# A change to a kernel

A Trainium2 kernel in Tile. Each change is traced through the code before it is run; then its result is given, and at the end why.

## The inputs

From the reference program:

~~~python
kernel_name = 'mk_adj_preln_d4_adj_128_4bd874'
~~~

The reference program's inputs, by name, type and shape:

~~~text
x: float32 [32, 512, 128]
adj: float32 [512, 512]
L0_gnn_W: float32 [2, 128, 128]
L0_gnn_e: float32 [1, 256]
L0_gnn_bias: float32 [128]
L1_gnn_Theta1: float32 [640, 128]
L1_gnn_bias: float32 [128]
L2_gnn_psi_w: float32 [128, 128]
L2_gnn_psi_b: float32 [128]
L2_gnn_phi1_w: float32 [256, 128]
L2_gnn_phi1_b: float32 [128]
L2_gnn_phi2_w: float32 [128, 128]
L2_gnn_phi2_b: float32 [128]
L3_gnn_q: float32 [128, 128]
L3_gnn_k: float32 [128, 128]
L3_gnn_v: float32 [128, 128]
~~~

## The kernel

This version passes the check below. Parts that the changes do not touch are left out, as marked.

~~~python
import math
from contextlib import ExitStack
import concourse.bass as bass
import concourse.tile as tile
from concourse import mybir
from concourse.masks import make_identity
from concourse._compat import with_exitstack
F32 = mybir.dt.float32
F16 = mybir.dt.float16
BF16 = mybir.dt.bfloat16
AF = mybir.ActivationFunctionType
OP = mybir.AluOpType
AX = mybir.AxisListType
P = 128
QR = 32
NQR = P // QR
# ... lines 17 to 39 left out
):
    nc = tc.nc
    B, N, D = x.shape
    NT = N // P
    NE = e_l0.shape[1]
    NK = NE // P
    NQ = B // 2
    const = ctx.enter_context(tc.tile_pool(name="const", bufs=1))
# ... lines 48 to 50 left out
    work = ctx.enter_context(tc.tile_pool(name="work", bufs=4))
    bounce = ctx.enter_context(tc.tile_pool(name="bounce", bufs=4, space=bass.MemoryType.DRAM))
    def bank(name):
        return psum.tile([P, 512], F32, tag="bank", name=name)
    def tiles(ap):
        return ap.rearrange("p (t f) -> p t f", f=D)
    def blk(t):
        return slice(t * P, (t + 1) * P)
    def square_tile(name):
        return const.tile([P, NT, N], F32, tag="square", name=name, bufs=4)
# ... lines 61 to 68 left out
    adj_s = square_tile("adj_s")
# ... lines 70 to 72 left out
    xq, xt = [], []
# ... lines 74 to 77 left out
    for _ in range(NQ // 4):
# ... lines 79 to 90 left out
    def spread(w, n):
        return w[:, None, :].to_broadcast([P, n, D])
    load_x(0)
    load_x(1)
    w0 = const.tile([P, 2, D], F32, name="w0")
    nc.sync.dma_start(w0, w_l0.rearrange("o f g -> f o g"))
    ecol = const.tile([P, NK], F32, name="ecol")
    nc.sync.dma_start(ecol, e_l0.rearrange("o (k p) -> p (o k)", p=P))
    elast = const.tile([P, 1], F32, name="elast")
    nc.sync.dma_start(elast, bass.AP(tensor=e_l0.tensor, offset=e_l0.offset + NE - 1, ap=[[0, P], [1, 1]]))
# ... lines 101 to 107 left out
    th = load_rows(theta, "th")
    b1 = load_bcast(bias_l1, "b1")
# ... lines 110 to 112 left out
    phi1b = const.tile([P, 1], F32, name="phi1b")
# ... lines 114 to 117 left out
    last = ctx.enter_context(tc.tile_pool(name="last", bufs=1))
    prep_scope = ExitStack()
    prep = prep_scope.enter_context(tc.tile_pool(name="prep", bufs=1))
    by_source = tc.manual_schedule(engines={mybir.EngineType.PE, mybir.EngineType.DVE,
                                            mybir.EngineType.Activation, mybir.EngineType.Pool})
    by_source.__enter__()
    cols = prep.tile([P, N], F16, name="cols")
    nc.gpsimd.iota(cols, pattern=[[1, N]], base=0, channel_multiplier=0,
                   allow_small_or_imprecise_dtypes=True)
    rows = prep.tile([P, NT], F32, name="rows")
    nc.gpsimd.iota(rows, pattern=[[P, NT]], base=0, channel_multiplier=1,
# ... lines 129 to 136 stand in the diff
    minus_half = const.tile([P, NT, 2], F32, name="minus_half")
    nc.vector.memset(minus_half, -0.5)
    zero = const.tile([P, 1], F32, name="zero")
    nc.vector.memset(zero, 0.0)
    ones = const.tile([P, P], F32, name="ones")
    nc.vector.memset(ones, 1.0)
    upto = prep.tile([P, NT, N], F16, name="upto")
    for t in range(NT):
        nc.vector.tensor_scalar(upto[:, t, :], cols, rows[:, t : t + 1], None, OP.is_ge)
    shift, scale = {}, {}
    def ln_stats(q):
        for _ in stats_steps(q):
            pass
    def stats_steps(q, powers=False):
        st = stats.tile([P, NT, 2, 3], F32, tag="bn", name=f"bn_{q}", bufs=4)
        for k in range(NT):
            b, t = divmod(2 * k, NT)
            nc.vector.bn_stats(st[:, k].rearrange("p e s -> p (e s)"),
                               xt[q][:, b, t : t + 2, :].rearrange("p t f -> p f t"))
            yield
        sd = stats.tile([P, NT, 2], F32, tag="sd", name=f"sd_{q}", bufs=4)
        rs = stats.tile([P, NT, 2], F32, tag="rs", name=f"rs_{q}")
        sh = stats.tile([P, NT, 2], F32, tag="sh", name=f"sh_{q}")
        if powers:
            nc.gpsimd.tensor_scalar(sd, st[:, :, :, 2], 1.0 / D, EPS, OP.mult, OP.add)
            nc.gpsimd.tensor_tensor(rs, sd, minus_half, OP.pow)
            nc.gpsimd.tensor_mul(sh, st[:, :, :, 1], rs)
            nc.gpsimd.tensor_scalar(sh, sh, -1.0, None, OP.mult)
        else:
            nc.scalar.activation(sd, st[:, :, :, 2], AF.Sqrt, bias=eps, scale=1.0 / D)
            yield
# ... lines 168 to 173 left out
    def normed_tile(q):
        return work.tile([P, 2, NT, D], F32, tag="h", name=f"h_{q}", bufs=3)
# ... lines 176 to 182 left out
    def normed(q):
        h = normed_tile(q)
        for _ in normed_steps(q, h):
            pass
        return h
    def feature_major(name):
        return work.tile([P, NQR, 2, P], F32, tag="hT", name=name, bufs=4)
    def pe_steps(h, name, hT, copy=nc.scalar.copy):
        ps = [bank(f"p_{name}_{b}") for b in range(2)]
        for b in range(2):
            for t in range(NT):
                nc.tensor.transpose(ps[b][:, blk(t)], h[:, b, t, :], ident)
        yield
        for b, p in enumerate(ps):
            copy(hT[:, :, b, :].rearrange("p b (a c) -> p b a c", c=QR), crossed(p))
    def transposed(h, name):
        done = {}
        for _ in turn_steps(h, name, done):
            pass
        return done[name]
    def turn_steps(h, name, done):
        hb = late.tile([P, NQR, 2, NT, QR], F32, tag="hb", name=f"hb_{name}", bufs=2)
        for b in range(2):
            nc.vector.transpose(hb[:, :, b].rearrange("p j t r -> p t j r"),
                                h[:, b].rearrange("p t (j c) -> p t j c", c=QR))
            yield
        d = bounce.tile([NQR, QR, NQR, 2 * P], F32, tag="d", name=f"d_{name}")
        for i in range(NQR):
            nc.sync.dma_start(d[:, :, i, :].rearrange("j c e -> c j e"),
                              hb[i * QR : (i + 1) * QR].rearrange("c j b t r -> c j (b t r)"))
        hT = feature_major(name)
        nc.sync.dma_start(hT.rearrange("p i b n -> p (i b n)"), d.rearrange("j c i e -> (j c) (i e)"))
        done[name] = hT
    H = N // 2
    sums = {}
# ... lines 218 to 224 stand in the diff
                              (a21, OP.subtract, a11, a21), (s4, OP.subtract, a12, s2)):
            tc.keep_in_program_order(eng.tensor_tensor(out, p, q, op))
            yield
# ... lines 228 to 234 stand in the diff
                                             (a21, a21, 0, 0, True), (s4, s2, 2, 0, True)):
            for k in range(2):
                b = pt[bank_of + k][:, half * H : half * H + H]
                if out is s1:
                    nc.vector.tensor_add(out[:, k], b, p[:, k])
                elif first:
                    nc.vector.tensor_sub(out[:, k], b, p[:, k])
                else:
                    nc.vector.tensor_sub(out[:, k], p[:, k], b)
    def right_blocks(half, name, engs):
        right = {}
        for _ in right_steps(half, name, engs, right):
            pass
        return right
# ... lines 249 to 259 stand in the diff
            engs[i].tensor_sub(t[i], p, q)
            yield
    ORDER = ((1, "a", True), (6, "c", True), (5, "d", True), (7, "c", False), (2, "a", False),
             (4, "c", False), (3, "d", False))
    def products(name, form, left, right, evict):
        banks = {}
        for k, g, first in ORDER:
            if first:
                banks[g] = bank(f"p_{name}_{g}")
            form(banks[g], left[k], right[k], first)
            evict(k, banks[g])
            yield
    def by_feature(p, a, b, first):
        for k in range(2):
            nc.tensor.matmul(p[:, :H], b[:, k, :], a[:, k, :], start=(first and k == 0),
                             stop=(k == 1), skip_group_check=True)
    def by_token(p, a, b, first):
        for i in range(2):
            for k in range(2):
                nc.tensor.matmul(p[:, i * 2 * D : (i + 1) * 2 * D], a[:, k, blk(i)], b[:, k],
                                 start=(first and i == 0 and k == 0), stop=(k == 1),
# ... lines 281 to 287 stand in the diff
                nc.scalar.copy(m1[0], p)
            elif k == 6:
                nc.vector.tensor_add(m1[1], p, m1[0])
            elif k == 7:
                nc.vector.tensor_add(m1[2], p, m1[0])
            elif k == 5:
                return
            elif k == 2:
                nc.scalar.copy(dst[:, 0, :H], p)
            elif k == 4:
                nc.vector.tensor_add(dst[:, 0, H:], p, m1[0])
            elif k == 3:
                nc.vector.tensor_add(dst[:, 1, :H], p, m1[1])
        def evict2(k, p):
            evict(k, p)
            if k == 5:
                held.append(p)
            if k == 7:
                nc.vector.tensor_add(dst[:, 1, H:], held[0][:, :H], m1[2])
        held = []
        return products(name, by_feature, left, right, evict2)
    def at(hT, b):
        return lambda t: hT[:, t, b, :]
    def columns(xT):
        return lambda t: xT[:, blk(t)]
    def projected(name, *terms):
        p = bank(name)
        for t in range(NT):
            for i, (hT, w) in enumerate(terms):
                nc.tensor.matmul(p[:, blk(t)], hT(t), w, start=(i == 0),
                                 stop=(i == len(terms) - 1))
        return tiles(p)
    def quad_tile(name):
        return work.tile([P, 2, 2 * N + 2 * NT], F32, tag="quad", name=name, bufs=2)
    def bias(r):
        x11 = xq[r][:, :, 0, 0:2, :]
        nc.gpsimd.tensor_add(x11, x11, b0[:, None, None, :].to_broadcast([P, 2, 2, D]))
    g, rights = {}, {}
    def project_steps(q, hT, copy=nc.scalar.copy):
        r, w = divmod(q, 2)
        if w == 0:
            if r % 3 == 2:
                g[r] = square_tile(f"g_{r}").rearrange("p t (b w f) -> p t b w f", b=2, w=2)
            else:
                t = quad_tile(f"g_{r}").rearrange("p w e -> p (w e)")[:, : 4 * N]
                g[r] = t.rearrange("p (t b w f) -> p t b w f", t=NT, b=2, w=2)
        pg = [projected(f"p_g_{q}_{b}", (at(hT, b), w0[:, 1, :])) for b in range(2)]
        yield
        for b in range(2):
            copy(g[r][:, :, b, w, :], pg[b])
    def right_of(r):
        rights[r] = {}
        return right_steps(lambda J, b: g[r][:, 2 * J : 2 * J + 2, b], f"g_{r}", [nc.gpsimd] * 4, rights[r])
    def go(steps, n=99):
        for _ in range(n):
            if next(steps, steps) is steps:
                return
    def transpose_rows(banks, src, t):
# ... lines 346 to 361 stand in the diff
        nc.vector.tensor_scalar(m[:, t, :], adj_s[:, t, :], 0.0, None, OP.is_gt, OP.add,
                                accum_out=rc[:, t : t + 1])
    rch = prep.tile([P, NT], F16, name="rch")
    nc.vector.tensor_copy(rch, rc)
# ... lines 366 to 378 stand in the diff
            nc.tensor.matmul(pi[:, t : t + 1], upto[:, s, blk(t)], rch[:, s : s + 1],
                             start=(s == 0), stop=(s == t))
    pc = bank("p_count")
    for t in range(NT):
        nc.tensor.matmul(pc, rch[:, t : t + 1].to_broadcast([P, P]), upto[:, t, :],
                         start=(t == 0), stop=(t == NT - 1))
    incl = prep.tile([P, NT], F32, name="incl")
    nc.vector.tensor_copy(incl, pi[:, :NT])
    before = prep.tile([P, NT], F32, name="before")
# ... lines 388 to 401 stand in the diff
            nc.tensor.matmul(pg[kk], of_row[:, t, blk(kk)], m[:, t, :], start=(t == 0), stop=(t == NT - 1))
    for kk in range(NK):
# ... lines 404 to 410 stand in the diff
    at_col = prep.tile([P, NK, N], BF16, name="at_col")
    at_part = prep.tile([P, 3, NK, N], BF16, name="at_part")
    ecoln = prep.tile([P, NK], F32, name="ecoln")
    nc.gpsimd.tensor_scalar(ecoln, ecol, -1.0, None, OP.mult)
    parts = []
    for i in range(3):
        eh = prep.tile([P, NK], BF16, name=f"eh_{i}")
        nc.gpsimd.tensor_copy(eh, ecoln)
        part = prep.tile([P, NK], F32, name=f"part_{i}")
        nc.gpsimd.tensor_copy(part, eh)
        if i < 2:
# ... lines 422 to 434 stand in the diff
    for kk in range(NK):
        w = prep.tile([P, N], F32, tag="scan", name=f"scan_{kk}", bufs=1)
        nc.vector.tensor_tensor_scan(w, pg[kk], zero.to_broadcast([P, N]), bk[:, kk : kk + 1], OP.add, OP.add)
        s = prep.tile([P, N], F16, tag="scr", name=f"scr_c{kk}", bufs=2)
# ... lines 439 to 454 stand in the diff
    nc.tensor.transpose(p[:, blk(0)], qw, ident)
# ... lines 456 to 461 stand in the diff
        nc.vector.tensor_scalar(at_row[:, kk, :], cols, row_of[:, kk : kk + 1], None, OP.is_equal)
        nc.vector.tensor_scalar(at_col[:, kk, :], cols, col_of[:, kk : kk + 1], -1.0, OP.is_equal, OP.mult)
    for kk in range(NK):
        for i in range(3):
            nc.vector.tensor_scalar(at_part[:, i, kk, :], cols, col_of[:, kk : kk + 1],
                                    parts[i][:, kk : kk + 1], OP.is_equal, OP.mult)
    diag = prep.tile([P, NT, P], F32, name="diag")
    least = prep.tile([P, NT], F32, name="least")
    total = prep.tile([P, NT], F32, name="total")
    scores = {}
# ... lines 472 to 479 stand in the diff
                nc.tensor.matmul(pv, at_row[:, kk, blk(t)], at_part[:, i, kk, :], start=(kk == 0 and i == 0),
                                 stop=(kk == NK - 1 and i == 2))
# ... lines 482 to 493 stand in the diff
        own = split(att[:, t, :])[:, :, t, :]
        d = diag[:, t, :].rearrange("p (b c) -> p b c", c=QR)
        nc.gpsimd.tensor_mul(d, own, ident.rearrange("p (b c) -> p b c", c=QR))
        nc.gpsimd.tensor_sub(own, own, d)
    for t in range(NT):
        score_rows(t)
    next(turned[1])
    next(project[0])
    p_qk = bank("p_qk")
# ... lines 503 to 511 stand in the diff
    scaled_rows(NT - 1, us[-1])
    next(project[0], None)
    nc.scalar.copy(qk, p_qk[:, :D])
    pt = [bank(f"p_attT_{j}") for j in range(NT)]
    transpose_rows(pt, att, 0)
    next(project[1])
    transpose_rows(pt, att, 1)
    transpose_rows(pt, att, 2)
    transpose_rows(pt, att, 3)
    go(ln[2], NT + 1)
# ... lines 522 to 534 stand in the diff
    late = ctx.enter_context(tc.tile_pool(name="late", bufs=4))
# ... lines 536 to 542 stand in the diff
        else:
            nc.gpsimd.tensor_mul(split(s), src, split(scale))
        return s
    def loads(r):
        if r == NQ // 2 - 1:
            x_tile(last, 1)
# ... lines 549 to 558 stand in the diff
        go(normed_steps(q, h[q]))
    def turn(q):
        if q not in turning:
            turning[q] = turn_steps(h[q], f"hT0_{q}", hT)
# ... lines 563 to 590 stand in the diff
                nc.vector.tensor_add(u[1], pv, u[0])
            elif k == 5:
                held["d"] = pv
            elif k == 7:
                nc.vector.tensor_add(u[2], pv, u[0])
                nc.vector.tensor_add(u[2], held["d"], u[2])
            elif k == 2:
                diagonal(p, 0, 0, False)
                nc.vector.tensor_add(x_of(0, 0), of_pairs(pv), x_of(0, 0))
            elif k == 4:
                diagonal(p, 1, 0, False)
                nc.vector.tensor_add(x_of(1, 0), of_pairs(pv), x_of(1, 0))
            elif k == 3:
                diagonal(p, 0, 1, False)
                nc.vector.tensor_add(x_of(0, 1), of_pairs(pv), x_of(0, 1))
        def add(I, b, i):
            nc.gpsimd.tensor_add(x_of(I, b), x_of(I, b), of_pairs(u[i]))
        more = r + 1 < NQ // 2
        nothing = iter(())
        stats_a, stats_c = ahead.get(A + 5, nothing), ahead.get(C + 5, nothing)
        own_a, own_c = own.pop(A - 2, nothing), own.pop(C - 2, nothing)
# ... lines 612 to 645 stand in the diff
            if i == 0:
                if C + 2 < NQ:
                    go(turn(C + 2))
                if A + 4 < NQ:
                    normalise(A + 4)
                diagonal_of(r, 1)
                add(1, 0, 0)
            elif i == 1:
                add(0, 1, 1)
                if more:
                    go(projection(A + 2))
# ... lines 657 to 662 left out
            elif i == 3:
                add(1, 1, 2)
                if C + 4 < NQ:
                    normalise(C + 4)
                if r >= 3:
                    go(sums_ahead, 2)
            elif i == 4:
                if A + 4 < NQ:
                    go(turn(A + 4))
            elif i == 5:
                if more:
                    go(projection(C + 2))
                    go(right_of(r + 1))
                    diagonal_of(r + 1, 0)
                go(stats_c, NT + 1)
                go(own_c, NT)
            elif i == 6:
# ... lines 680 to 697 stand in the diff
        round0(NQ // 2 - 1)
# ... lines 699 to 729 stand in the diff
        if r not in values:
            values[r] = quad_tile(f"qkh_hv_{r}")
        return values[r][:, b]
    def layer2(q):
        h = normed(q)
        yield
        hT = transposed(h, f"hT2_{q}")
        yield
        yield
# ... lines 739 to 745 stand in the diff
        right = right_blocks(lambda J, b: feat[b][:, 2 * J : 2 * J + 2, :], f"feat_{q}", [nc.gpsimd] * 4)
# ... lines 747 to 754 stand in the diff
                xi = xt[q][:, b, i : i + 2, :]
                tc.keep_in_program_order(nc.gpsimd.tensor_add(xi, xi, spread(phi2b, 2)))
        yield
        h1T = msgT
        for b in range(2):
            ph = bank(f"p_phi1_{q}_{b}")
            nc.tensor.matmul(ph, phi1[:, 1, :], hT[:, :, b, :], start=True, stop=False)
            nc.tensor.matmul(ph, phi1[:, 0, :], msgT[:, b], start=False, stop=True)
            nc.scalar.activation(crossed(h1T[:, b]), split(ph), AF.Relu, bias=phi1b)
        yield
        for b in range(2):
            po = projected(f"p_l2_{q}_{b}", (columns(h1T[:, b]), phi2))
            nc.vector.tensor_add(xt[q][:, b], po, xt[q][:, b])
        ln_stats(q)
    def layer3(q):
        h = normed(q)
        yield
        hT = transposed(h, f"hT3_{q}")
        yield
        yield
        for b in range(2):
            pp = bank(f"p_qkh_{q}_{b}")
            nc.tensor.matmul(pp, qk, hT[:, :, b, :], start=True, stop=True)
            both = values_tile(q, b)
            qkh = both[:, :N]
            nc.vector.tensor_copy(crossed(qkh), split(pp))
            pv = projected(f"p_hv_{q}_{b}", (at(hT, b), vw))
            hv = both[:, N : N + NT * (D + 1)].rearrange("p (t f) -> p t f", f=D + 1)
            nc.vector.memset(hv[:, :, D : D + 1], 1.0)
            nc.vector.tensor_copy(hv[:, :, :D], pv)
            yield
            ex = square_tile(f"ex_{q}_{b}")
            for t in range(NT):
                ps = bank(f"p_score_{q}_{b}_{t}")
                nc.tensor.matmul(ps, hT[:, t, b, :], qkh, start=True, stop=True)
                nc.scalar.activation(ex[:, t, :], ps, AF.Tanh, scale=1.0 / (8.0 * math.sqrt(D)))
# ... lines 791 to 794 left out
            yield
            out_r = out[2 * q + b].rearrange("(t p) f -> p t f", p=P)
            rsum = stats.tile([P, NT], F32, tag="rsum", name=f"rsum_{q}_{b}", bufs=4)
            final = b == 1 and q == NQ - 1
            n = 1 if final else 2
            for i0 in range(0, NT, n):
                po = bank(f"p_av_{q}_{b}_{i0}").rearrange("p (i f) -> p i f", i=2)[:, :n]
                for i in range(n):
                    for t in range(NT):
                        nc.tensor.matmul(po[:, i, : D + 1], ex[:, t, blk(i0 + i)], hv[:, t, :],
                                         start=(t == 0), stop=(t == NT - 1))
                nc.vector.reciprocal(rsum[:, i0 : i0 + n], po[:, :, D])
                for i in range(n):
                    xi = xt[q][:, b, i0 + i, :]
                    nc.vector.scalar_tensor_tensor(xi, po[:, i, :D], rsum[:, i0 + i : i0 + i + 1], xi,
                                                   OP.mult, OP.add)
                if final:
                    nc.sync.dma_start(out_r[:, i0, :], xt[q][:, b, i0, :])
            if not final:
                nc.sync.dma_start(out_r, xt[q][:, b])
    adjTx = []
    def square():
        sq = square_tile("sq")
        load_crossed(sq, adj)
        adjTx.append(square_tile("adjTx"))
# ... lines 820 to 839 stand in the diff
    while waiting or active:
        if waiting:
            active += waiting.pop(0)
        if not waiting and len(active) == 2:
            active.reverse()
        active = [g for g in active if next(g, active) is not active]
_INS = [
    "x", "adj", "L0_gnn_W", "L0_gnn_e", "L0_gnn_bias", "L1_gnn_Theta1", "L1_gnn_bias",
    "L2_gnn_psi_w", "L2_gnn_psi_b", "L2_gnn_phi1_w", "L2_gnn_phi1_b", "L2_gnn_phi2_w",
    "L2_gnn_phi2_b", "L3_gnn_q", "L3_gnn_k", "L3_gnn_v",
]
_OUTS = [((32, 512, 128), "float32")]
def kernel(**inputs):
# ... lines 853 to 855 left out
    from concourse import mybir as _mybir
    from concourse.bass_utils import run_bass_kernel_spmd as _run
    nc = _bacc.Bacc("TRN2", target_bir_lowering=False, num_devices=1)
    arrays, args = {}, []
    for name in _INS:
        a = _np.ascontiguousarray(inputs[name])
        arrays[f"in_{name}_dram"] = a
        args.append(nc.dram_tensor(f"in_{name}_dram", a.shape, _mybir.dt.from_np(a.dtype), kind="ExternalInput").ap())
    for i, (shape, dtype) in enumerate(_OUTS):
        dt = _mybir.dt.from_np(_np.dtype(dtype))
        args.append(nc.dram_tensor(f"out_{i}_dram", shape, dt, kind="ExternalOutput").ap())
# ... lines 867 to 871 left out
~~~

## The check

Each version is built for the chip and then run in the instruction-level simulator with its race detector on. The run must end, and the outputs must be finite and agree with the reference within bounds. A version can fail by a data race, a semaphore race, a deadlock, NaN or inf, wrong values, a read of memory that it has not written, or a refusal by the build. The simulator fills memory that was never written with NaN and refuses most reads of bytes that still belong to an earlier tile. Tile gives a tile its slot at its first write; tiles of one tag take their slots in the order in which the code first writes them, while other ready work may be reordered; a deadlock over slots is found when the kernel is built. The race detector takes semaphore waits and drains, with what follows from them, as order. Queue order serves between TensorE's matmuls and transposes, except in the row-tile case below; on another engine it does not order a compute instruction's write after an earlier compute instruction's read, whatever the distance. It also counts as data races, when nothing orders them, two engines on one PSUM bank and 32-partition quadrant, reads included; two matmuls from different row tiles of one tiling mode into one bank and quadrant; and two Pool instructions in which different Q7 cores both read or both write the same 16 partitions, the cores being counted from each operand's start partition. A wait on an engine's compute instruction covers its earlier compute instructions. Most reads of SBUF or PSUM bytes last written under another tensor's name are refused, padding included.

## Change 1, to the kernel above

~~~diff
--- before.py
+++ after.py
@@ -129,8 +129,6 @@
                    allow_small_or_imprecise_dtypes=True)
     ident = const.tile([P, P], F32, name="ident")
     make_identity(nc, ident)
-    identh = prep.tile([P, P], BF16, name="identh")
-    nc.gpsimd.tensor_copy(identh, ident)
     eps = const.tile([P, 1], F32, name="eps")
     nc.vector.memset(eps, EPS)
     nc.scalar.activation(prep.tile([P, 1], F32, name="powers"), eps, AF.Exp)
@@ -218,7 +216,7 @@
     def sum_steps(mat, name, eng=nc.gpsimd):
         a11, a12 = mat[:, 0:2, 0:H], mat[:, 2:4, 0:H]
         a21, a22 = mat[:, 0:2, H:N], mat[:, 2:4, H:N]
-        extra = const.tile([P, 3, 2, H], F32, tag="sums", name=f"sums_{name}", bufs=3)
+        extra = const.tile([P, 3, 2, H], F32, tag="sums", name=f"sums_{name}", bufs=2)
         s1, s2, s4 = extra[:, 0], extra[:, 1], extra[:, 2]
         sums[name] = {1: a11, 2: a12, 3: s4, 4: a22, 5: s1, 6: s2, 7: a21}
         for out, op, p, q in ((s1, OP.add, a21, a22), (s2, OP.subtract, s1, a11),
@@ -228,7 +226,7 @@
     def att_sums():
         a11, a12 = attT[:, 0:2, 0:H], attT[:, 2:4, 0:H]
         a21, a22 = attT[:, 0:2, H:N], attT[:, 2:4, H:N]
-        extra = const.tile([P, 3, 2, H], F32, tag="sums", name="sums_att", bufs=3)
+        extra = const.tile([P, 3, 2, H], F32, tag="sums", name="sums_att", bufs=2)
         s1, s2, s4 = extra[:, 0], extra[:, 1], extra[:, 2]
         sums["att"] = {1: a11, 2: a12, 3: s4, 4: a22, 5: s1, 6: s2, 7: a21}
         for out, p, bank_of, half, first in ((s1, a21, 2, 1, False), (s2, s1, 0, 0, False),
@@ -249,11 +247,11 @@
     def right_steps(half, name, engs, right):
         b11, b12, b21, b22 = half(0, 0), half(0, 1), half(1, 0), half(1, 1)
         if len(b11.shape) == 4:
-            t = [work.tile([P, 2, 2, D], F32, tag="rt", name=f"rt_{name}_{i}", bufs=4) for i in range(4)]
+            t = [work.tile([P, 2, 2, D], F32, tag="rt", name=f"rt_{name}_{i}", bufs=6) for i in range(4)]
         else:
             t = []
             for i in range(2):
-                two = work.tile([P, 2, 2, D], F32, tag="rt", name=f"rt_{name}_{i}", bufs=4)
+                two = work.tile([P, 2, 2, D], F32, tag="rt", name=f"rt_{name}_{i}", bufs=6)
                 t += [two[:, 0], two[:, 1]]
         right.update({1: b11, 2: b21, 3: b22, 4: t[3], 5: t[0], 6: t[1], 7: t[2]})
         for i, (p, q) in enumerate(((b12, b11), (b22, t[0]), (b22, b12), (b21, t[1]))):
@@ -281,7 +279,8 @@
                                  skip_group_check=True)
     def u_tile(name):
         return work.tile([P, 2, H], F32, tag="u", name=f"u_{name}", bufs=3)
-    def mixed(name, left, right, dst, m1):
+    def mixed(name, left, right, dst):
+        m1 = dst[:, 0, H:], dst[:, 1, :H], dst[:, 1, H:]
         def evict(k, p):
             p = p[:, :H]
             if k == 1:
@@ -346,16 +345,6 @@
         for j in range(NT):
             nc.tensor.transpose(banks[j][:, blk(t)], src[:, t, blk(j)], ident)
     adjT = last.tile([P, NT, N], F32, tag="x", name="adjT")
-    cheb = square_tile("cheb")
-    def cheb_rows(i):
-        p = bank(f"p_cheb_{i}")
-        for t in range(NT):
-            if t == 2:
-                yield
-            nc.tensor.matmul(p, adjT[:, t, blk(i)], adj_s[:, t, :], start=(t == 0), stop=(t == NT - 1))
-        yield
-        nc.scalar.mul(cheb[:, i, :], p, 2.0)
-        nc.gpsimd.tensor_sub(cheb[:, i, blk(i)], cheb[:, i, blk(i)], ident)
     m = prep.tile([P, NT, N], BF16, name="m")
     rc = prep.tile([P, NT], F32, name="rc")
     for t in range(NT):
@@ -366,13 +355,6 @@
     att = square_tile("att")
     for t in range(NT):
         nc.gpsimd.tensor_scalar(att[:, t, :], m[:, t, :], -1.0, -NEG, OP.add, OP.mult)
-    pt = [bank(f"p_adjT_{j}") for j in range(NT)]
-    for t in range(NT):
-        transpose_rows(pt, adj_s, t)
-    for j in range(NT):
-        nc.scalar.copy(adjT[:, j, :], pt[j])
-    adjT_d = bounce.tile([N, N], F32, tag="adjT", name="adjT_d", bufs=1)
-    nc.sync.dma_start(adjT_d.rearrange("(t p) w -> p t w", p=P), adjT)
     pi = bank("p_incl")
     for t in range(NT):
         for s in range(t + 1):
@@ -388,14 +370,12 @@
     nc.vector.tensor_sub(before, incl, rc)
     befh = prep.tile([P, NT], BF16, name="befh")
     nc.vector.tensor_scalar(befh, before, float(NE), None, OP.min)
-    pieces = [cheb_rows(i) for i in range(NT)]
-    next(pieces[0])
     of_row = prep.tile([P, NT, NE], BF16, name="of_row")
     pb = bank("p_before")
     pg = [bank(f"p_row_{kk}") for kk in range(NK)]
     for t in range(NT):
-        s = prep.tile([P, NE], F16, tag="lt", name=f"lt_{t}", bufs=2)
-        nc.vector.tensor_scalar(s, cols[:, :NE], incl[:, t : t + 1], None, OP.is_lt)
+        s = prep.tile([P, NE], F16, tag="lt", name=f"lt_{t}", bufs=4)
+        nc.gpsimd.tensor_scalar(s, cols[:, :NE], incl[:, t : t + 1], None, OP.is_lt)
         nc.vector.scalar_tensor_tensor(of_row[:, t, :], cols[:, :NE], before[:, t : t + 1], s,
                                        OP.is_ge, OP.mult)
         for kk in range(NK):
@@ -404,7 +384,13 @@
         for t in range(NT):
             nc.tensor.matmul(pb[:, kk : kk + 1], of_row[:, t, blk(kk)], befh[:, t : t + 1],
                              start=(t == 0), stop=(t == NT - 1))
-    next(pieces[0])
+    pt = [bank(f"p_adjT_{j}") for j in range(NT)]
+    for t in range(NT):
+        transpose_rows(pt, adj_s, t)
+    for j in range(NT):
+        nc.scalar.copy(adjT[:, j, :], pt[j])
+    adjT_d = bounce.tile([N, N], F32, tag="adjT", name="adjT_d", bufs=1)
+    nc.sync.dma_start(adjT_d.rearrange("(t p) w -> p t w", p=P), adjT)
     row_of = prep.tile([P, NK], F32, name="row_of")
     col_of = prep.tile([P, NK], F32, name="col_of")
     at_row = prep.tile([P, NK, N], BF16, name="at_row")
@@ -422,13 +408,19 @@
             nc.gpsimd.tensor_sub(ecoln, ecoln, part)
         parts.append(part)
     elastn = prep.tile([P, 1], F32, name="elastn")
-    nc.vector.tensor_scalar(elastn, elast, -1.0, None, OP.mult)
+    nc.gpsimd.tensor_scalar(elastn, elast, -1.0, None, OP.mult)
+    us = [prep.tile([P, N], F32, tag="u", name=f"u_{t}", bufs=NT) for t in range(NT)]
+    def entries(t):
+        nc.scalar.mul(us[t], m[:, t, :], elastn)
+        nc.gpsimd.tensor_add(att[:, t, :], us[t], att[:, t, :])
+    entries(0)
     for kk in range(NK):
         s = prep.tile([P, N], F16, tag="scr", name=f"scr_r{kk}", bufs=2)
         nc.vector.tensor_scalar(s, pc, rows[:, kk : kk + 1], None, OP.is_le, OP.add,
                                 accum_out=row_of[:, kk : kk + 1])
     ln = [stats_steps(q, powers=q < 2) for q in range(4)]
     go(ln[0])
+    entries(1)
     go(ln[1])
     bk = prep.tile([P, NK], F32, name="bk")
     nc.vector.tensor_copy(bk, pb[:, :NK])
@@ -439,16 +431,12 @@
         nc.vector.tensor_scalar(s, w, rows[:, kk : kk + 1], None, OP.is_le, OP.add,
                                 accum_out=col_of[:, kk : kk + 1])
     h = {q: normed_tile(q) for q in range(3)}
-    hT = {q: feature_major(f"hT0_{q}") for q in range(3)}
+    hT = {q: feature_major(f"hT0_{q}") for q in range(4)}
     normal = [normed_steps(q, h[q]) for q in range(3)]
     copies = [nc.scalar.copy, nc.vector.tensor_copy, nc.scalar.copy]
     turned = [pe_steps(h[q], f"hT0_{q}", hT[q], copies[q]) for q in range(3)]
     project = [project_steps(q, hT[q], copies[q]) for q in range(3)]
-    next(pieces[0], None)
     go(normal[0])
-    next(pieces[1])
-    next(pieces[1])
-    next(pieces[1], None)
     next(turned[0])
     next(turned[0], None)
     p = bank("p_qk_t")
@@ -456,6 +444,9 @@
     nc.tensor.transpose(p[:, blk(1)], kw, ident)
     qkT = prep.tile([P, 2, D], F32, name="qkT")
     nc.scalar.copy(qkT, tiles(p)[:, :2, :])
+    go(normal[1], 4)
+    entries(2)
+    entries(3)
     go(normal[1])
     bias(0)
     for kk in range(NK):
@@ -472,8 +463,7 @@
     def score_rows(t):
         ph = bank(f"p_first_{t}")
         for kk in range(NK):
-            nc.tensor.matmul(ph, at_row[:, kk, blk(t)], at_col[:, kk, :], start=(kk == 0), stop=False)
-        nc.tensor.matmul(ph, identh, m[:, t, :], start=False, stop=True)
+            nc.tensor.matmul(ph, at_row[:, kk, blk(t)], at_col[:, kk, :], start=(kk == 0), stop=(kk == NK - 1))
         pv = bank(f"p_val_{t}")
         for kk in range(NK):
             for i in range(3):
@@ -482,12 +472,11 @@
         scores[t] = ph, pv
     def softmax_rows(t):
         ph, pv = scores[t]
-        u = prep.tile([P, N], F32, tag="u", name=f"u_{t}", bufs=NT)
+        u = us[t]
         nc.vector.scalar_tensor_tensor(u, ph, elastn, att[:, t, :], OP.mult, OP.add)
         nc.vector.tensor_tensor_reduce(u, pv, u, 1.0, 3.0e38, OP.add, OP.min, least[:, t : t + 1])
         nc.scalar.activation(u, u, AF.Exp, bias=least[:, t : t + 1], scale=-1.0,
                              accum_out=total[:, t : t + 1])
-        return u
     def scaled_rows(t, u):
         nc.vector.reciprocal(total[:, t : t + 1], total[:, t : t + 1])
         nc.scalar.mul(split(att[:, t, :]), crossed(u), total[:, t : t + 1])
@@ -503,9 +492,8 @@
     nc.tensor.matmul(p_qk[:, :D], qkT[:, 0, :], qkT[:, 1, :], start=True, stop=True)
     qk = const.tile([P, D], F32, name="qk")
     attT = square_tile("attT")
-    us = []
     for t in range(NT):
-        us.append(softmax_rows(t))
+        softmax_rows(t)
         if t > 0:
             scaled_rows(t - 1, us[t - 1])
     next(turned[1], None)
@@ -522,13 +510,8 @@
     next(project[1], None)
     go(ln[2])
     go(right_of(0))
-    adiag = const.tile([P, N], F32, name="adiag")
-    p = bank("p_adiag")
-    for t in range(NT):
-        nc.tensor.matmul(p[:, blk(t)], ones, diag[:, t, :], start=True, stop=True)
     for j in (0, 1, 2, 3):
         (nc.vector.tensor_copy if j == 1 else nc.scalar.copy)(attT[:, j, :], pt[j])
-    nc.scalar.copy(adiag, p)
     go(normal[2])
     att_sums()
     prep_scope.close()
@@ -536,7 +519,7 @@
     for _ in range(NQ // 4, NQ // 2 - 1):
         x_tile(late, NQ // 4 - 1)
     def straight(hT, b, scale, name):
-        s = late.tile([P, N], F32, tag="hs", name=name, bufs=4)
+        s = late.tile([P, N], F32, tag="hs", name=name, bufs=6)
         src = hT[:, :, b, :].rearrange("p b (a c) -> p a b c", c=QR)
         if scale is None:
             nc.gpsimd.tensor_copy(split(s), src)
@@ -549,10 +532,13 @@
         for b in range(4 * r, 4 * r + 4):
             tc.keep_in_program_order(load_x(b))
     def late_sums():
-        for name, mat in (("adj", adj_s), ("cheb", cheb)):
-            yield from sum_steps(mat, name)
+        yield from sum_steps(adj_s, "adj")
+        for out, op, p, q in ((1, OP.add, 1, 3), (2, OP.add, 2, 4), (0, OP.subtract, 0, 2)):
+            tc.keep_in_program_order(nc.gpsimd.tensor_tensor(th[:, out, :], th[:, p, :], th[:, q, :], op))
+            yield
+        tc.keep_in_program_order(nc.gpsimd.tensor_scalar(th[:, 2, :], th[:, 2, :], 2.0, None, OP.mult))
     ahead = {q: stats_steps(q) for q in range(4, NQ)}
-    own, turning, hd = {}, {}, {}
+    own, turning, hd, adiag = {}, {}, {}, []
     sums_ahead = late_sums()
     def normalise(q):
         h[q] = normed_tile(q)
@@ -563,28 +549,36 @@
         next(turning[q])
         return turning[q]
     def projection(q):
-        return project_steps(q, hT[f"hT0_{q}"] if q > 2 else hT[q])
+        return project_steps(q, hT[f"hT0_{q}"] if q > 3 else hT[q])
     def diagonal_of(r, b):
         for q in (2 * r, 2 * r + 1):
-            src = hT[f"hT0_{q}"] if q > 2 else hT[q]
-            hd[q, b] = straight(src, b, adiag, f"hd_{q}_{b}")
+            src = hT[f"hT0_{q}"] if q > 3 else hT[q]
+            hd[q, b] = straight(src, b, adiag[0], f"hd_{q}_{b}")
+    def x_block(r, I, b):
+        return xq[r][:, :, b, 2 * I : 2 * I + 2, :]
+    def of_pairs(ap):
+        return ap.rearrange("p i (w f) -> p w i f", w=2)
+    def halves(p):
+        return p.rearrange("p (i e) -> p i e", i=2)
+    def straight_block(p, src, I, weight, first):
+        for i in range(2):
+            for w in range(2):
+                nc.tensor.matmul(p[:, (2 * i + w) * D : (2 * i + w + 1) * D], src(w)[:, blk(2 * I + i)], weight,
+                                 start=(first and i == 0 and w == 0), stop=True, skip_group_check=True)
     def round0(r):
         now = rights.pop(r)
+        if r == 0:
+            adiag.append(work.tile([P, N], F32, tag="rt", name="adiag", bufs=6))
+            p_adiag = bank("p_adiag")
         A, C = 2 * r, 2 * r + 1
         def x_of(I, b):
-            return xq[r][:, :, b, 2 * I : 2 * I + 2, :]
-        def of_pairs(ap):
-            return ap.rearrange("p i (w f) -> p w i f", w=2)
+            return x_block(r, I, b)
         def diagonal(p, I, b, first):
-            for i in range(2):
-                for w in range(2):
-                    nc.tensor.matmul(p[:, (2 * i + w) * D : (2 * i + w + 1) * D], hd[A + w, b][:, blk(2 * I + i)],
-                                     w0[:, 0, :], start=(first and i == 0 and w == 0), stop=True,
-                                     skip_group_check=True)
+            straight_block(p, lambda w: hd[A + w, b], I, w0[:, 0, :], first)
         u = [u_tile(f"l0_{r}_{i}") for i in range(3)]
         held = {}
         def evict(k, p):
-            pv = p.rearrange("p (i e) -> p i e", i=2)
+            pv = halves(p)
             if k == 1:
                 nc.vector.tensor_add(tiles(u[0].rearrange("p i e -> p (i e)")), tiles(p), spread(b0, NT))
             elif k == 6:
@@ -612,34 +606,39 @@
         for i, _ in enumerate(products(f"l0_{r}", by_token, sums["att"], now, evict)):
             if r == 0:
                 if i == 0:
+                    pass
+                elif i == 1:
+                    for t in range(NT):
+                        nc.tensor.matmul(p_adiag[:, blk(t)], ones, diag[:, t, :], start=True, stop=True)
+                    nc.scalar.copy(adiag[0], p_adiag)
                     diagonal_of(0, 0)
                     diagonal_of(0, 1)
-                    next(turned[2])
-                elif i == 1:
                     add(1, 0, 0)
                     add(0, 1, 1)
+                    next(turned[2])
                     go(ln[3], NT + 1)
                     go(turned[2])
                     go(ln[3])
                     normalise(3)
                     go(ahead[4], NT)
-                    next(pieces[2])
                 elif i == 2:
-                    go(turn(3))
                     go(ahead[4])
-                    normalise(4)
+                    turned.append(pe_steps(h[3], "hT0_3", hT[3]))
                 elif i == 3:
                     add(1, 1, 2)
-                    go(projection(A + 2))
-                    next(pieces[2])
+                    go(projection(2))
+                    go(turned[3])
+                    normalise(4)
                     go(ahead[5], NT)
                 elif i == 4:
-                    go(pieces[2])
                     bias(1)
+                    go(turn(4))
                     go(ahead[5])
+                elif i == 5:
+                    go(projection(3))
+                    go(right_of(1))
+                    diagonal_of(1, 0)
                     normalise(5)
-                elif i == 5:
-                    go(turn(4))
                 elif i == 6:
                     go(stats_c, NT)
                 continue
@@ -680,18 +679,11 @@
                 go(stats_c)
         p = bank(f"p_l0_{r}_e")
         diagonal(p, 1, 1, True)
-        nc.vector.tensor_add(x_of(1, 1), of_pairs(p.rearrange("p (i e) -> p i e", i=2)), x_of(1, 1))
+        nc.vector.tensor_add(x_of(1, 1), of_pairs(halves(p)), x_of(1, 1))
         if r == 0:
-            next(pieces[3])
-            go(projection(C + 2))
-            go(right_of(1))
-            diagonal_of(1, 0)
-            go(pieces[3])
             go(stats_c)
         go(own_c)
         own[A], own[C] = stats_steps(A), stats_steps(C)
-        if r == 3:
-            nc.gpsimd.tensor_add(th12, th[:, 1:3, :], th[:, 3:5, :])
         if r + NQ // 4 < NQ // 2:
             loads(r + NQ // 4)
     def layer0_last():
@@ -699,31 +691,88 @@
         go(own[NQ - 2])
         go(own[NQ - 1])
         yield
-    def layer1(q):
-        h = normed(q)
-        yield
-        hT = transposed(h, f"hT1_{q}")
-        right = right_blocks(lambda J, b: h[:, b, 2 * J : 2 * J + 2, :], f"h_{q}", [nc.gpsimd] * 4)
-        yield
-        x12 = quad_tile(f"x12T_{q}")
-        x1T, x2T = (x12[:, i, : 2 * N].rearrange("p (b w) -> p b w", b=2) for i in range(2))
-        u = [u_tile(f"x12_{q}_{i}") for i in range(3)]
-        mixes = (mixed(f"x1T_{q}", sums["adj"], right, x1T, [t[:, 0] for t in u]),
-                 mixed(f"x2T_{q}", sums["cheb"], right, x2T, [t[:, 1] for t in u]))
-        for _ in zip(*mixes):
+    x1 = []
+    def layer1(r):
+        A, C = 2 * r, 2 * r + 1
+        h, hT, right, hs = {}, {}, {}, {}
+        def turned(q):
+            hT[q] = transposed(h[q], f"hT1_{q}")
+            right[q] = right_blocks(lambda J, b: h[q][:, b, 2 * J : 2 * J + 2, :], f"h_{q}", [nc.gpsimd] * 4)
+        def x1T(q):
+            if not x1:
+                x1.append(square_tile("x1T").rearrange("p (w b) e -> p w b e", w=2))
+            return x1[0][:, q % 2]
+        def first(q):
+            for _ in mixed(f"x1T_{q}", sums["adj"], right[q], x1T(q)):
+                pass
+            for b in range(2):
+                hs[q, b] = straight(hT[q], b, None, f"hs_{q}_{b}")
+        def weighed(q):
+            for b in range(2):
+                p = projected(f"p_w_{q}_{b}", (columns(hs[q, b]), th[:, 1, :]), (columns(x1T(q)[:, b]), th[:, 2, :]))
+                nc.scalar.copy(w1[:, :, b, q % 2, :], p)
+        h[A] = normed(A)
+        yield
+        turned(A)
+        h[C] = normed(C)
+        yield
+        first(A)
+        turned(C)
+        yield
+        first(C)
+        w1 = quad_tile(f"w_{r}").rearrange("p w e -> p (w e)")[:, : 4 * N]
+        w1 = w1.rearrange("p (t b w f) -> p t b w f", t=NT, b=2, w=2)
+        weighed(A)
+        yield
+        weighed(C)
+        right2 = right_blocks(lambda J, b: w1[:, 2 * J : 2 * J + 2, b], f"w_{r}", [nc.gpsimd] * 4)
+        yield
+        u = [u_tile(f"l1_{r}_{i}") for i in range(3)]
+        held = {}
+        def own(p, I, b, first):
+            straight_block(p, lambda w: hs[A + w, b], I, th[:, 0, :], first)
+        def each(y):
+            return y.rearrange("p w (i f) -> p w i f", i=2)
+        def spread_bias():
+            return b1[:, None, None, :].to_broadcast([P, 2, 2, D])
+        def finish(y, I, b):
+            x = x_block(r, I, b).rearrange("p w i f -> p w (i f)")
+            nc.vector.scalar_tensor_tensor(x, y, 0.0, x, OP.max, OP.add)
+        def done(p, y, I, b):
+            nc.vector.tensor_add(each(y), of_pairs(halves(p)), each(y))
+            finish(y, I, b)
+        def evict(k, p):
+            pv = of_pairs(halves(p))
+            if k == 1:
+                nc.vector.tensor_add(each(u[0]), pv, spread_bias())
+            elif k == 6:
+                nc.vector.tensor_add(each(u[1]), pv, each(u[0]))
+            elif k == 5:
+                held["d"] = pv
+            elif k == 7:
+                nc.vector.tensor_add(each(u[2]), pv, each(u[0]))
+                nc.vector.tensor_add(each(u[2]), held["d"], each(u[2]))
+            elif k == 2:
+                own(p, 0, 0, False)
+                y = work.tile([P, 2, H], F32, tag="rt", name=f"y1_{r}", bufs=6)
+                nc.vector.tensor_add(each(y), pv, spread_bias())
+                finish(y, 0, 0)
+            elif k == 4:
+                own(p, 1, 0, False)
+                done(p, u[0], 1, 0)
+            elif k == 3:
+                own(p, 0, 1, False)
+                done(p, u[1], 0, 1)
+        for _ in products(f"l1_{r}", by_token, sums["adj"], right2, evict):
             pass
-        hs = [straight(hT, b, None, f"hs_{q}_{b}") for b in range(2)]
-        yield
-        for b in range(2):
-            po = projected(f"p_l1_{q}_{b}", (columns(hs[b]), th[:, 0, :]), (columns(x1T[:, b]), th12[:, 0, :]),
-                           (columns(x2T[:, b]), th12[:, 1, :]))
-            y = late.tile([P, NT, D], F32, tag="hs", name=f"y1_{q}_{b}", bufs=4)
-            nc.vector.tensor_add(y, po, spread(b1, NT))
-            nc.vector.scalar_tensor_tensor(xt[q][:, b], y, 0.0, xt[q][:, b], OP.max, OP.add)
-        if q == NQ - 1:
-            yield
-            yield
-        ln_stats(q)
+        p = bank(f"p_l1_{r}_e")
+        own(p, 1, 1, True)
+        done(p, u[2], 1, 1)
+        if C == NQ - 1:
+            yield
+            yield
+        ln_stats(A)
+        ln_stats(C)
     msgs, values = [], {}
     def values_tile(q, b):
         r = q + 2 * b
@@ -739,7 +788,7 @@
         feat = []
         for b in range(2):
             pf = projected(f"p_feat_{q}_{b}", (at(hT, b), psi))
-            feat.append(late.tile([P, NT, D], F32, tag="hs", name=f"feat_{q}_{b}", bufs=4))
+            feat.append(late.tile([P, NT, D], F32, tag="hs", name=f"feat_{q}_{b}", bufs=6))
             nc.vector.tensor_add(feat[b], pf, spread(psib, NT))
             nc.scalar.activation(feat[b], feat[b], AF.Relu)
         yield
@@ -747,8 +796,7 @@
         if q % 2 == 0:
             msgs.append(quad_tile(f"msgT_{q}"))
         msgT = msgs[-1][:, q % 2, : 2 * N].rearrange("p (b w) -> p b w", b=2)
-        u = [u_tile(f"msg_{q}_{i}") for i in range(2)]
-        for _ in mixed(f"msgT_{q}", sums["sq"], right, msgT, [u[0][:, 0], u[0][:, 1], u[1][:, 0]]):
+        for _ in mixed(f"msgT_{q}", sums["sq"], right, msgT):
             pass
         for b in range(2):
             for i in range(0, NT, 2):
@@ -820,20 +868,20 @@
         load_crossed(adjTx[0], adjT_d)
         yield
         for i in range(NT):
-            s = late.tile([P, N], F32, tag="hs", name=f"sq_{i}", bufs=4)
+            s = late.tile([P, N], F32, tag="hs", name=f"sq_{i}", bufs=6)
             nc.gpsimd.tensor_mul(split(s), crossed(sq[:, i, :]), crossed(sq[:, i, :]))
             nc.gpsimd.tensor_copy(sq[:, i, :], s)
         yield from sum_steps(sq, "sq")
-    th12 = const.tile([P, 2, D], F32, name="th12")
     for r in range(NQ // 2 - 1):
         round0(r)
     by_source.__exit__(None, None, None)
     next_layer = layer1(0)
     next(next_layer)
-    waiting = [[next_layer, layer0_last(), layer1(1)]]
-    waiting += [[layer1(q)] for q in range(2, NQ)]
+    waiting = [[next_layer, layer0_last()], [layer1(1)]]
+    for r in range(2, NQ // 2):
+        waiting += [[], [layer1(r)]]
     waiting[5].append(square())
-    waiting[-1].insert(0, layer2(0))
+    waiting[-1].append(layer2(0))
     waiting += [[layer2(q)] for q in range(1, NQ)]
     waiting += [[layer3(q)] for q in range(NQ)]
     active = []
~~~

### Trace

1. The diff in order.
   - `identh` is removed.
   - Tag "sums" goes from 3 to 2 slots. Tag "rt" goes from 4 to 6.
   - `mixed` keeps its partial sums in `dst`.
   - `cheb` and its matmuls go. The `p_adjT` transposes move after the `pg`/`pb` matmuls.
   - `lt` moves to Pool with 4 slots. `elastn` moves to Pool.
   - `entries` is new, and the `us` tiles are now made up front. `hT` now covers q=0..3.
   - `score_rows` loses its `identh` matmul.
   - `adiag` becomes an "rt" tile filled in round 0. Tag "hs" goes from 4 to 6.
   - `late_sums` rewrites `th` in place. The turn and projection of q=3 are rescheduled.
   - `layer1` works on pairs with `x1T`, a quad tile `w_r` and `by_token`. The waiting list is rebuilt.

2. Algebra. The old result is x·th0 + x1·(th1+th3) + x2·(th2+th4), where x1 = Aᵀx and x2 = 2(Aᵀ)²x − x. The new operations give th1' = th1+th3, then th2' = th2+th4, then th0' = th0−th2', then th2' doubled. The new result is x·th0' + Aᵀ(x·th1' + x1·th2'), which is equal. `by_token` contracts `a[:, k, blk(i)]` over rows and so gives Aᵀb, the same orientation as `by_feature`.

3. Is `th` finished before `weighed`? `go(sums_ahead, 2)` runs in rounds 3..6, eight nexts. Four run the adj sums and three run the `th` operations. The eighth runs the doubling and ends. Round 7 adds spare calls, and `weighed(A)` of pair 0 comes at iteration 3. This closes.

4. Does `mixed` overwrite a live partial? k=1 writes `dst[:,0,H:]`, k=6 writes `dst[:,1,:H]`, and k=7 writes `dst[:,1,H:]` and adds `held[0]` in place. k=2 writes the untouched `dst[:,0,:H]`. k=4 and k=3 update their own partial in place, and no later step needs the old value. It closes.

5. Evictions in `layer1`. u0 = P1+b, u1 = P6+u0, and u2 = P6+P7+u0+P5. Bank a gives P1+P2+own and bias is added. Bank c gives P6+P7+P4+own+u0. Bank d gives P5+P3+own+u1. The last bank gives own+u2. All four blocks are right.
   In `straight_block` with `first=True`, one start clears the whole 2 KiB bank's bits and the other three pieces overwrite. The Trainium skill's PSUM page states this for `first_mm`. Each vector instruction has one PSUM input. Shapes agree: `each(u)` is [P,2,2,128], like `of_pairs`.

6. Softmax. Old: elastn·(m − sel) + att. New: `us[t] = m*elastn` is added into att, then `ph*elastn + att` with ph = −sel. These are equal, and adding 0 or adding to 0 loses nothing. The `ph` group now stops at `kk == NK - 1`. `entries(0..3)` all precede `softmax_rows`, and DVE overwrites `us[t]` after Pool's read, an edge Tile tracks.

7. Prologue banks. `pi` is freed by the `incl` copy. `pc`, `pb` and NK `pg` banks live beside four `p_adjT`. For NK=2 that is 8. With more, the transposes would wait for DVE reads of `pc` or `pb`, which depend on no `p_adjT`. There is no cycle.

8. Layer-0 tags.
   - hT in round 0: tiles 0 and 1 are freed at i=1, 3 is written at i=3 and 4 at i=4. Round 1 writes 5, so 2, 3, 4, 5 make four. `diagonal_of(1,1)` frees 2 and 3 before 6.
   - rt: four rights plus `adiag` make 5. At i=5 only `b22` remains to be multiplied, so the next four fit.
   - `pe_steps(h[3], ...)` is made at i=2, after `normalise(3)` at i=1. `projection(3)` reads `hT[3]` because of `q > 3`.

9. Layer-1 tags. Pair r runs steps s0..s5 and pair r+1 starts two iterations later.
   - hs: at iteration 4, pair 0 holds 4 and pair 1 takes 2, which is 6. At iteration 5, s5 of pair 0 comes before s3 of pair 1.
   - `sq_0` at iteration 8 would be a seventh. It waits for pair 2's s5, whose products need no new hs tile, so there is no cycle.
   - rt: right2 (4) plus the next pair's 2 make 6. `y1` is written at k=2, after k=6, 5, 7 have freed three.
   - Before round 7, `adiag` plus `rights_7` are 5 and h_0 wants 2. The second waits for round-7 products, which need no later rt tile.
   - h: at most 3, also when `layer2(0)` joins. quad: at most 2.
   - square: adj_s, x1T, sq, adjTx make 4, since att, attT and the g tiles are dead by then.
   - sums: att and adj, then sq after round 7.

10. Space. "rt" and "hs" add 4 KiB each. "sums" gives back 6 KiB, `adiag` 2 KiB and `th12` 1 KiB. The total does not grow.

11. Is `diag` still alive when `adiag` is made? `diag = prep.tile([P, NT, P], ...)` is in `prep`. `prep_scope.close()` runs before `round0(0)`, where at i=1 `nc.tensor.matmul(p_adiag[:, blk(t)], ones, diag[:, t, :], ...)` reads it, and `late` is opened in between. So this read comes after its pool is closed.
   Which late writes could hit those bytes? The first hs write is in `diagonal_of(0, 0)`. It reads `adiag[0]`, so it follows the diag matmuls by data. `hb` for q=4 comes at i=4 and the late x loads at the end of round 0. In source order no late tile is first written before the read.
   The x loads and `hb` lack a data edge to the matmul. Their order rests on the tile's release, which Tile makes depend on all accessors of `diag`, this matmul included. With that no cycle arises, because neither the matmul, which needs `ones`, `diag` and a bank, nor the PE work that `manual_schedule` puts before it needs a late tile. Whether the builder refuses a read after the scope has closed is not printed.

12. `lt` on Pool reads SBUF only (`cols`, `incl`), so the no-PSUM rule holds. Four slots cover four trips.

13. Weighing. Algebra, slots, banks and flags close. The riskiest access is the `diag` read after `prep_scope.close()`. It is held by the release that waits for every accessor, and by the first `hs` write depending on `adiag`. A refusal or a race there is possible but not shown. The forecast is a narrow pass.

Verdict before the run: it passes the check (chance of passing: 57 in 100).

### Result

The version passed the check.

## Why change 1 passed

A near version was refused by the build:

~~~text
AssertionError: scalar_tensor_tensor: in0 lowers to [[512, 128], [128, 2], [256, 2], [1, 128]], which has 3 free dimensions of more than one element; the compiler back end takes at most two besides the partition dimension (contiguous dimensions merge: slice or rearrange the operand so that they do, or issue one scalar_tensor_tensor per outer index) (the compiler back end: "ScalarTensorTensor instruction requires 2D or 3D inputs")
  line 761, in layer1: for _ in products(f"l1_{r}", by_token, sums["adj"], right2, evict):
  line 268, in products: evict(k, banks[g])
  line 754, in evict: finish(halves(y.rearrange("p t f -> p (t f)")), 0, 0)
[cut]
~~~

From that version to this one:

~~~diff
--- before.py
+++ after.py
@@ -732,25 +732,30 @@
         def own(p, I, b, first):
             straight_block(p, lambda w: hs[A + w, b], I, th[:, 0, :], first)
+        def each(y):
+            return y.rearrange("p w (i f) -> p w i f", i=2)
+        def spread_bias():
+            return b1[:, None, None, :].to_broadcast([P, 2, 2, D])
+        def finish(y, I, b):
+            x = x_block(r, I, b).rearrange("p w i f -> p w (i f)")
+            nc.vector.scalar_tensor_tensor(x, y, 0.0, x, OP.max, OP.add)
         def done(p, y, I, b):
-            nc.vector.tensor_add(y, halves(p), y)
+            nc.vector.tensor_add(each(y), of_pairs(halves(p)), each(y))
             finish(y, I, b)
-        def finish(y, I, b):
-            x = x_block(r, I, b)
-            nc.vector.scalar_tensor_tensor(x, of_pairs(y), 0.0, x, OP.max, OP.add)
         def evict(k, p):
+            pv = of_pairs(halves(p))
             if k == 1:
-                nc.vector.tensor_add(tiles(u[0].rearrange("p i e -> p (i e)")), tiles(p), spread(b1, NT))
+                nc.vector.tensor_add(each(u[0]), pv, spread_bias())
             elif k == 6:
-                nc.vector.tensor_add(u[1], halves(p), u[0])
+                nc.vector.tensor_add(each(u[1]), pv, each(u[0]))
             elif k == 5:
-                held["d"] = halves(p)
+                held["d"] = pv
             elif k == 7:
-                nc.vector.tensor_add(u[2], halves(p), u[0])
-                nc.vector.tensor_add(u[2], held["d"], u[2])
+                nc.vector.tensor_add(each(u[2]), pv, each(u[0]))
+                nc.vector.tensor_add(each(u[2]), held["d"], each(u[2]))
             elif k == 2:
                 own(p, 0, 0, False)
-                y = work.tile([P, NT, D], F32, tag="rt", name=f"y1_{r}", bufs=6)
-                nc.vector.tensor_add(y, tiles(p), spread(b1, NT))
-                finish(halves(y.rearrange("p t f -> p (t f)")), 0, 0)
+                y = work.tile([P, 2, H], F32, tag="rt", name=f"y1_{r}", bufs=6)
+                nc.vector.tensor_add(each(y), pv, spread_bias())
+                finish(y, 0, 0)
             elif k == 4:
                 own(p, 1, 0, False)
~~~

The place nearest to a refusal is the added `scalar_tensor_tensor` in `finish`. The message gives the deciding rule: this instruction takes at most two free dimensions of more than one element besides the partition dimension, after contiguous ones merge.

In the near version `in0` was `of_pairs(y)`. It split each row into w and f and walked w outside i, giving `[[512, 128], [128, 2], [256, 2], [1, 128]]`, three free dimensions that cannot merge. The first call that failed was at k == 2, before any simulation.

The passing version stores y with w outermost. `y` is `[P, 2, H]`, with H = 256, and goes in unpermuted. `x_block(r, I, b).rearrange("p w i f -> p w (i f)")` merges i and f, which adjoin in the x tile, so x has two free dimensions, 2 and 256.

The permutation moves to `tensor_add`, through `each(y)` and `of_pairs(halves(p))`, where the build accepted three free dimensions. Values stay paired: both views run w, i, f, and `spread_bias()` repeats the same D values over w and i.

The rest holds by code. The `th` fold finishes within eight nexts, each partial in `dst` is last read by the very instruction that overwrites it, and `diag` is read before the first `hs` write, which depends on `adiag`.

On a chip. No chip run of this version is shown, and a pass in the simulator leaves that open.

The trace in hindsight. The forecast was right. Steps 2 to 5 carried it: the algebra, the `th` order and the evictions recount correctly, as do the slot counts of steps 8 and 9 apart from the one for `sq_0`. That one is the false step. Step 5 checked PSUM inputs and shapes but never counted the free dimensions of `finish`, the very spot where the near version was refused. Step 13 named the `diag` read instead. That read after `prep_scope.close()` rested on unprinted builder behaviour; the pass settles that this build and simulator accept it. Step 9 put `sq_0` at iteration 8 as a seventh hs tile. By the printed code `square` joins at iteration 6 with `waiting[5]` and has one yield before its loop, so `sq_0` comes at iteration 7, after pair 1's s5. Pair 2 then holds four hs tiles, so `sq_0` is the fifth and does not have to wait for pair 2's s5. The conclusion that no cycle arises still stands. Step 7's count of 8 banks rests on NK = 2, which follows from the printed shape [1, 256] of `L0_gnn_e` and `NK = NE // P`. Step 10 left out the two extra `lt` slots and the removed `identh`; the build found room.

To carry over. When a change adds a `scalar_tensor_tensor` on rearranged operands, lower each operand to its steps and counts, merge contiguous dimensions, and check that at most two free ones remain; matching shapes are not enough.
